# A change to a kernel

A Trainium2 kernel in Tile for eight cores. Each change is traced through the code before it is run; then its result is given, and at the end why.

## The inputs

From the reference program:

~~~python
kernel_name = 'mk_decoder_preln_d1_seqx_r4_030a76'
~~~

The reference program's inputs, by name, type and shape, before any split over the cores:

~~~text
x: bfloat16 [8, 256, 256]
ctx_1024: bfloat16 [8, 77, 256]
L0_attn_Wq: bfloat16 [256, 256]
L0_attn_Wk: bfloat16 [256, 256]
L0_attn_Wv: bfloat16 [256, 256]
L0_attn_Wo: bfloat16 [256, 256]
L0_xattn_Wq: bfloat16 [256, 256]
L0_xattn_bq: bfloat16 [256]
L0_xattn_Wk: bfloat16 [256, 256]
L0_xattn_bk: bfloat16 [256]
L0_xattn_Wv: bfloat16 [256, 256]
L0_xattn_bv: bfloat16 [256]
L0_xattn_Wo: bfloat16 [256, 256]
L0_xattn_bo: bfloat16 [256]
L0_ffn_w1: bfloat16 [1024, 256]
L0_ffn_conv_w: bfloat16 [1024, 1, 3]
L0_ffn_conv_b: bfloat16 [1024]
L0_ffn_w2: bfloat16 [256, 1024]
~~~

## The kernel

This version passes the check below. Lines that stand in the diff are not repeated here, as marked.

~~~python
import concourse.bass as bass
import concourse.tile as tile
from concourse import mybir
from concourse.kernels.custom_comms.mesh import tile_mesh_allgather_device
ALU = mybir.AluOpType
ACT = mybir.ActivationFunctionType
AX = mybir.AxisListType
BF = mybir.dt.bfloat16
FH = mybir.dt.float16
F32 = mybir.dt.float32
P = 128
H = 16
# ... lines 13 to 28 stand in the diff
        xs = sb.tile([P, 2, 256], BF, name="xs")
# ... lines 30 to 73 stand in the diff
        F = sb.tile([P, 2, 2, H, 32], FH, name="F")
# ... lines 75 to 86 stand in the diff
        G.memset(wqp[:], 0.0)
        wkp = sb.tile([P, 2, H, 32], BF, name="wkp")
        G.memset(wkp[:], 0.0)
        bqp = sb.tile([1, 2, H, 32], BF, name="bqp")
        G.memset(bqp[:], 0.0)
        v2 = sb.tile([P, H, 17], BF, name="v2")
# ... lines 93 to 176 stand in the diff
                T.matmul(kvp[:, gi], lhsT=F[:, t, 1, 4 * gi:4 * gi + 4, :].rearrange("p h e -> p (h e)"),
                         rhs=vn[:, t, 4 * gi:4 * gi + 4, :].rearrange("p h e -> p (h e)"),
                         start=t == 0, stop=t == 1)
        kvs = sb.tile([P, 4, 68], BF, name="kvs")
        V.tensor_tensor(out=kvs[:], in0=kvp[:], in1=msk[:].rearrange("p g j e -> p g (j e)"), op=ALU.mult)
        G.tensor_copy(out=kv0[:, 0:68], in_=kvs[:, 0])
        acc = [pmt([P, 272]) for _ in range(2)]
        for nt in range(2):
            for gi in range(4):
                if gi == 0:
                    T.matmul(acc[nt][:], lhsT=FT[0][:, 0, nt * P:(nt + 1) * P], rhs=kv0[:], start=True, stop=False,
                             skip_group_check=True)
                else:
                    T.matmul(acc[nt][:, gi * 68:(gi + 1) * 68], lhsT=FT[0][:, gi, nt * P:(nt + 1) * P],
                             rhs=kvs[:, gi], start=False, stop=False, skip_group_check=True)
        for pr in range(8):
            gi, jj = pr // 2, pr % 2
            u = pu.tile([P, 2, 2, 256], F32, name="u")
            for j2 in range(2):
                j = 2 * jj + j2
                for mt in range(2):
                    T.matmul(u[:, j2, mt], lhsT=FT[1][32 * j:32 * j + 18, gi, mt * P:(mt + 1) * P],
                             rhs=FT[0][32 * j:32 * j + 18, gi, :], start=True, stop=True, skip_group_check=True)
# ... lines 200 to 263 stand in the diff
        for dt in range(2):
            T.transpose(out=ps[:, dt, 0:77], in_=ctx[0:77, dt * P:(dt + 1) * P], identity=idb[0:77, 0:77])
        S.copy(out=ctxT[:], in_=ps[:, :, 0:77])
        ps = pmt([P, 2, 4])
        for a in range(2):
            for gi in range(4):
                T.matmul(ps[:, a, gi:gi + 1], lhsT=bqp[:, a, 4 * gi:4 * gi + 4, :].rearrange("p h e -> p (h e)"),
                         rhs=onesr[:, 0:1], start=True, stop=True, skip_group_check=True)
        bcol = sb.tile([P, 2, 4], F32, name="bcol")
        V.tensor_copy(out=bcol[:], in_=ps[:])
        k2T = sb.tile([P, 4, 77], BF, name="k2T")
        ps = pmt([P, 4, 77])
        for gi in range(4):
            for dt in range(2):
                T.matmul(ps[:, gi], lhsT=wkp[:, dt, 4 * gi:4 * gi + 4, :].rearrange("p h e -> p (h e)"),
                         rhs=ctxT[:, dt], start=dt == 0, stop=dt == 1)
        V.tensor_tensor(out=k2T[:], in0=ps[:], in1=bcol[:, 1].unsqueeze(2).to_broadcast([P, 4, 77]), op=ALU.add)
        ps = pmt([P, 256])
        for dt in range(2):
# ... lines 283 to 288 stand in the diff
            for g2 in range(2):
                gi = 2 * gp + g2
                for dt in range(2):
                    T.matmul(ps[:, g2], lhsT=wqp[:, dt, 4 * gi:4 * gi + 4, :].rearrange("p h e -> p (h e)"),
                             rhs=x1T[:, dt], start=dt == 0, stop=dt == 1)
            V.tensor_tensor(out=q2T[:, 2 * gp:2 * gp + 2], in0=ps[:],
                            in1=bcol[:, 0, 2 * gp:2 * gp + 2].unsqueeze(2).to_broadcast([P, 2, 256]), op=ALU.add)
        acc2 = [pmt([P, 272]) for _ in range(2)]
        for gp in range(2):
            for jj in range(2):
                u = pu.tile([P, 2, 2, 256], F32, name="u")
                for j2 in range(2):
                    j = 2 * jj + j2
                    for g2 in range(2):
                        gi = 2 * gp + g2
                        T.matmul(u[0:77, j2, g2], lhsT=k2T[32 * j:32 * j + 16, gi, :],
                                 rhs=q2T[32 * j:32 * j + 16, gi, :], start=True, stop=True, skip_group_check=True)
                pt = wk.tile([P, 2, 2, 256], BF, name="pt")
                S.activation(out=pt[0:77], in_=u[0:77], func=ACT.Exp, scale=0.25)
                for j2 in range(2):
                    for g2 in range(2):
                        h = 4 * (2 * gp + g2) + 2 * jj + j2
# ... lines 311 to 316 stand in the diff
            rec = wk.tile([P, 4, 4, 1], F32, name="rec2")
            V.reciprocal(out=rec[:], in_=a3[:, :, :, 16:17])
            V.tensor_tensor(out=a2[:, :, :, t].rearrange("p h j e -> p j h e"), in0=a3[:, :, :, 0:16],
                            in1=rec[:].to_broadcast([P, 4, 4, 16]), op=ALU.mult)
        a2T = sb.tile([P, 8, 4, 16], BF, name="a2T")
        ps = pmt([P, 4, P], BF)
# ... lines 323 to 442 stand in the diff
~~~

## The check

Each version is built for the chip and then run in the instruction-level simulator with its race detector on. The run must end, and the outputs must be finite and agree with the reference within bounds. A version can fail by a data race, a semaphore race, a deadlock, NaN or inf, wrong values, a read of memory that it has not written, or a refusal by the build. The simulator fills memory that was never written with NaN and refuses most reads of bytes that still belong to an earlier tile. Tile gives a tile its slot at its first write; tiles of one tag take their slots in the order in which the code first writes them, while other ready work may be reordered; a deadlock over slots is found when the kernel is built.

## Change 1, to the kernel above

~~~diff
--- before.py
+++ after.py
@@ -13,16 +13,18 @@
 MAGIC = 12582912.0
 def input_shard_spec():
     b = (("core_a", "core_b", "hbm"), None, None)
-    return {"x": b, "ctx_1024": b}
+    return {"x": b, "ctx_1024": b, "L0_ffn_w1": b[:2], "L0_ffn_w2": (None, b[0]), "L0_ffn_conv_w": b}
 def kernel(tc, ins, outs):
     nc = tc.nc
     out = outs[0]
     V, S, G, T = nc.vector, nc.scalar, nc.gpsimd, nc.tensor
+    GROUPS = [list(range(8))]
     with (
         tc.sbuf_pool(name="sb", bufs=1) as sb,
         tc.sbuf_pool(name="wk", bufs=2) as wk,
+        tc.psum_pool(name="px", bufs=1) as px,
         tc.psum_pool(name="pu", bufs=2) as pu,
-        tc.psum_pool(name="pm", bufs=4) as pm,
+        tc.psum_pool(name="pm", bufs=3) as pm,
     ):
         def pmt(shape, dt=F32):
             return pm.tile(shape, dt, name="m")
@@ -30,44 +32,39 @@
         nc.sync.dma_start(out=xs[:], in_=ins["x"][0].rearrange("(t p) d -> p t d", p=P))
         wn = sb.tile([P, 3, 2, 256], BF, name="wn")
         for i, nm in enumerate(["L0_attn_Wq", "L0_attn_Wk", "L0_attn_Wv"]):
-            eng = nc.scalar if i == 1 else nc.sync
-            eng.dma_start(out=wn[:, i], in_=ins[nm].rearrange("(t p) d -> p t d", p=P))
-        won = sb.tile([P, 2, 256], BF, name="won")
-        nc.scalar.dma_start(out=won[:], in_=ins["L0_attn_Wo"].rearrange("(t p) d -> p t d", p=P))
+            nc.sync.dma_start(out=wn[:, i], in_=ins[nm].rearrange("(t p) d -> p t d", p=P))
+        w1s = sb.tile([P, 256], BF, name="w1s")
+        nc.sync.dma_start(out=w1s[:], in_=ins["L0_ffn_w1"][:, :])
+        w2s = sb.tile([P, 2, P], BF, name="w2s")
+        nc.sync.dma_start(out=w2s[:], in_=ins["L0_ffn_w2"].rearrange("(t p) j -> p t j", p=P))
         ctx = sb.tile([P, 256], BF, name="ctx")
         nc.sync.dma_start(out=ctx[0:77, :], in_=ins["ctx_1024"][0])
+        won = sb.tile([P, 2, 256], BF, name="won")
+        nc.sync.dma_start(out=won[:], in_=ins["L0_attn_Wo"].rearrange("(t p) d -> p t d", p=P))
         xw = {}
+        for nm in ["Wk", "Wv", "Wq"]:
+            xw[nm] = sb.tile([P, 2, 256], BF, name="x" + nm)
+            nc.sync.dma_start(out=xw[nm][:], in_=ins["L0_xattn_" + nm].rearrange("(t p) d -> p t d", p=P))
         wop = sb.tile([P, 8, 256], BF, name="wop")
         for j in range(4):
-            nc.scalar.dma_start(out=wop[32 * j:32 * j + 32], in_=ins["L0_xattn_Wo"].rearrange("(l r) d -> r l d", r=32))
-        for nm in ["Wq", "Wk", "Wv"]:
-            xw[nm] = sb.tile([P, 2, 256], BF, name="x" + nm)
-            nc.sync.dma_start(out=xw[nm][:], in_=ins["L0_xattn_" + nm].rearrange("(t p) d -> p t d", p=P))
+            nc.sync.dma_start(out=wop[32 * j:32 * j + 32], in_=ins["L0_xattn_Wo"].rearrange("(l r) d -> r l d", r=32))
+        cw = sb.tile([P, 3], BF, name="cw")
+        nc.gpsimd.dma_start(out=cw[:], in_=ins["L0_ffn_conv_w"].rearrange("p a k -> p (a k)"))
         xb = sb.tile([1, 4, 256], BF, name="xb")
         for i, nm in enumerate(["bq", "bk", "bv", "bo"]):
             nc.gpsimd.dma_start(out=xb[:, i], in_=ins["L0_xattn_" + nm].rearrange("(a d) -> a d", a=1))
-        w1n = sb.tile([P, 8, 256], BF, name="w1n")
-        nc.sync.dma_start(out=w1n[:], in_=ins["L0_ffn_w1"].rearrange("(t p) d -> p t d", p=P))
-        w2n = sb.tile([P, 2, 1024], BF, name="w2n")
-        nc.sync.dma_start(out=w2n[:], in_=ins["L0_ffn_w2"].rearrange("(t p) d -> p t d", p=P))
-        cw = sb.tile([P, 8, 3], BF, name="cw")
-        nc.gpsimd.dma_start(out=cw[:], in_=ins["L0_ffn_conv_w"].rearrange("(t p) a k -> p t (a k)", p=P))
         cb = sb.tile([1, 1024], BF, name="cb")
         nc.gpsimd.dma_start(out=cb[:], in_=ins["L0_ffn_conv_b"].rearrange("(a d) -> a d", a=1))
+        eps = sb.tile([P, 1], F32, name="eps")
+        V.memset(eps[:], 1e-5)
+        junk = sb.tile([P, 1], F32, name="junk")
+        S.activation(out=junk[:], in_=eps[:], func=ACT.Sqrt)
         idb = sb.tile([P, P], BF, name="idb")
         V.memset(idb[:], 0.0)
         G.affine_select(out=idb[:], in_=idb[:], compare_op=ALU.not_equal, fill=1.0, base=0,
                         pattern=[[-1, P]], channel_multiplier=1)
         idh = sb.tile([P, P], FH, name="idh")
         V.tensor_copy(out=idh[:], in_=idb[:])
-        onesf = sb.tile([P, P], F32, name="onesf")
-        V.memset(onesf[:], 1.0)
-        onesr = sb.tile([1, 256], BF, name="onesr")
-        V.memset(onesr[:], 1.0)
-        eps = sb.tile([P, 1], F32, name="eps")
-        V.memset(eps[:], 1e-5)
-        nhalf = sb.tile([P, 1], F32, name="nhalf")
-        V.memset(nhalf[:], -0.5)
         sgn2 = sb.tile([P, 2, H], F32, name="sgn2")
         V.memset(sgn2[:, 0], 2.0)
         V.memset(sgn2[:, 1], -2.0)
@@ -75,12 +72,20 @@
         V.memset(F[:], 0.0)
         G.memset(F[:, :, 0, :, 17:19], 1.0)
         G.memset(F[:, :, 1, :, 18:19], 1.0)
+        onesf = sb.tile([P, P], F32, name="onesf")
+        V.memset(onesf[:], 1.0)
+        onesr = sb.tile([1, 256], BF, name="onesr")
+        V.memset(onesr[:], 1.0)
+        nhalf = sb.tile([P, 1], F32, name="nhalf")
+        V.memset(nhalf[:], -0.5)
+        off = sb.tile([P, 1], F32, name="off")
+        V.memset(off[:], -1536.0)
         msk = sb.tile([P, 4, 4, 17], BF, name="msk")
-        V.memset(msk[:], 0.0)
+        G.memset(msk[:], 0.0)
         for j in range(4):
-            V.memset(msk[32 * j:32 * j + 32, :, j, :], -1.0)
+            G.memset(msk[32 * j:32 * j + 32, :, j, :], -1.0)
         kv0 = sb.tile([P, 272], BF, name="kv0")
-        V.memset(kv0[:], 0.0)
+        G.memset(kv0[:], 0.0)
         vn = sb.tile([P, 2, H, 17], BF, name="vn")
         V.memset(vn[:], 1.0)
         wqp = sb.tile([P, 2, H, 32], BF, name="wqp")
@@ -93,84 +98,81 @@
         G.memset(v2[:], 1.0)
         xqT = sb.tile([P, 2, 258], FH, name="xqT")
         G.memset(xqT[:], 0.0)
-        def ln_stats(src, t, nm, use_pool):
+        def stats(src, mv, t):
             st = wk.tile([P, 6], F32, name="st")
             V.bn_stats(out=st[:], in_=src)
-            mv = sb.tile([P, 2], F32, name=f"mv{nm}{t}")
-            V.bn_aggr(out=mv[:], in_=st[:])
-            rs = sb.tile([P, 1], F32, name=f"rs{nm}{t}")
-            if use_pool:
-                ve = wk.tile([P, 1], F32, name="ve")
-                G.tensor_scalar(out=ve[:], in0=mv[:, 1:2], scalar1=1e-5, scalar2=None, op0=ALU.add)
-                G.tensor_tensor(out=rs[:], in0=ve[:], in1=nhalf[:], op=ALU.pow)
-            else:
-                ve = wk.tile([P, 1], F32, name="ve")
-                S.activation(out=ve[:], in_=mv[:, 1:2], func=ACT.Sqrt, bias=eps[:])
-                V.reciprocal(out=rs[:], in_=ve[:])
-            return mv, rs
+            V.bn_aggr(out=mv[:, t], in_=st[:])
+        def inv_std(mv, nm):
+            sd = sb.tile([P, 2], F32, name="sd" + nm)
+            S.activation(out=sd[:], in_=mv[:, :, 1], func=ACT.Sqrt, bias=eps[:])
+            rs = sb.tile([P, 2], F32, name="rs" + nm)
+            V.reciprocal(out=rs[:], in_=sd[:])
+            return rs
+        mva = sb.tile([P, 2, 2], F32, name="mva")
+        for t in range(2):
+            stats(xs[:, t], mva, t)
+        rsa = inv_std(mva, "a")
         xh = sb.tile([P, 2, 256], BF, name="xh")
         for t in range(2):
-            mv, rs = ln_stats(xs[:, t], t, "a", False)
-            V.tensor_scalar(out=xh[:, t], in0=xs[:, t], scalar1=mv[:, 0:1], scalar2=rs[:],
+            V.tensor_scalar(out=xh[:, t], in0=xs[:, t], scalar1=mva[:, t, 0:1], scalar2=rsa[:, t:t + 1],
                             op0=ALU.subtract, op1=ALU.mult)
-        def transpose_rows(src, nblk, ident, dst, name, ev):
-            ps = pmt([P, nblk, 256], src.dtype)
-            for b in range(nblk):
-                for t in range(2):
+        def transpose_rows(src, ident):
+            ps = pmt([P, 2, 256], src.dtype)
+            for t in range(2):
+                for b in range(2):
                     T.transpose(out=ps[:, b, t * P:(t + 1) * P], in_=src[:, t, b * P:(b + 1) * P], identity=ident[:])
-            ev(dst, ps)
+            return ps
         wT = sb.tile([P, 2, 768], BF, name="wT")
-        for dt in range(2):
-            ps = pmt([P, 768], BF)
-            for i in range(3):
+        for i in range(3):
+            ps = pmt([P, 2, 256], BF)
+            for dt in range(2):
                 for ot in range(2):
-                    T.transpose(out=ps[:, i * 256 + ot * P:i * 256 + ot * P + P],
-                                in_=wn[:, i, ot, dt * P:(dt + 1) * P], identity=idb[:])
-            if dt == 0:
-                V.tensor_copy(out=wT[:, dt], in_=ps[:])
-            else:
-                S.copy(out=wT[:, dt], in_=ps[:])
+                    T.transpose(out=ps[:, dt, ot * P:ot * P + P], in_=wn[:, i, ot, dt * P:(dt + 1) * P], identity=idb[:])
+            S.copy(out=wT[:, :, i * 256:(i + 1) * 256], in_=ps[:])
         xT = sb.tile([P, 2, 256], BF, name="xT")
-        transpose_rows(xh, 2, idb, xT, "xT", lambda d, p: V.tensor_copy(out=d[:], in_=p[:]))
+        ps = transpose_rows(xh, idb)
+        V.tensor_copy(out=xT[:], in_=ps[:])
         nrm = sb.tile([P, 2, 2 * H], F32, name="nrm")
+        am1 = sb.tile([P, 2, 2 * H], F32, name="am1")
+        r = sb.tile([P, 2, 2, H], F32, name="r")
         qk_ps = []
         for t in range(2):
             ps = pmt([P, 512])
             for dt in range(2):
                 T.matmul(ps[:], lhsT=xT[:, dt, t * P:(t + 1) * P], rhs=wT[:, dt, 0:512], start=dt == 0, stop=dt == 1)
             qk_ps.append(ps)
+        for t in range(2):
             sq = wk.tile([P, 512], F32, name="sq")
-            S.activation(out=sq[:], in_=ps[:], func=ACT.Square)
+            S.activation(out=sq[:], in_=qk_ps[t][:], func=ACT.Square)
             V.tensor_reduce(out=nrm[:, t], in_=sq[:].rearrange("p (h e) -> p h e", e=16), axis=AX.X, op=ALU.add)
+            V.tensor_scalar(out=am1[:, t], in0=nrm[:, t], scalar1=-1.0, scalar2=None, op0=ALU.add)
+            V.reciprocal(out=r[:, t].rearrange("p a h -> p (a h)"), in_=am1[:, t])
+            g = wk.tile([P, 2, H], F32, name="g")
+            V.tensor_tensor(out=g[:], in0=r[:, t], in1=sgn2[:], op=ALU.mult)
+            S.activation(out=F[:, t, 0, :, 16], in_=r[:, t, 0], func=ACT.Copy, scale=2.0)
+            S.activation(out=F[:, t, 1, :, 16], in_=r[:, t, 1], func=ACT.Copy, scale=2.0, bias=1.0)
+            S.activation(out=F[:, t, 1, :, 17], in_=r[:, t, 1], func=ACT.Copy, scale=2.0)
+            V.tensor_tensor(out=F[:, t, :, :, 0:16],
+                            in0=qk_ps[t][:].rearrange("p (a h e) -> p a h e", a=2, e=16),
+                            in1=g[:].unsqueeze(3).to_broadcast([P, 2, H, 16]), op=ALU.mult)
         for t in range(2):
             ps = pmt([P, 256])
             for dt in range(2):
                 T.matmul(ps[:], lhsT=xT[:, dt, t * P:(t + 1) * P], rhs=wT[:, dt, 512:768], start=dt == 0, stop=dt == 1)
             S.copy(out=vn[:, t, :, 0:16], in_=ps[:].rearrange("p (h e) -> p h e", e=16))
-        am1 = sb.tile([P, 2, 2, H], F32, name="am1")
-        V.tensor_scalar(out=am1[:].rearrange("p t a h -> p t (a h)"), in0=nrm[:], scalar1=-1.0, scalar2=None, op0=ALU.add)
-        r = sb.tile([P, 2, 2, H], F32, name="r")
-        V.reciprocal(out=r[:], in_=am1[:])
-        for t in range(2):
-            g = wk.tile([P, 2, H], F32, name="g")
-            V.tensor_tensor(out=g[:], in0=r[:, t], in1=sgn2[:], op=ALU.mult)
-            V.tensor_tensor(out=F[:, t, :, :, 0:16],
-                            in0=qk_ps[t][:].rearrange("p (a h e) -> p a h e", a=2, e=16),
-                            in1=g[:].unsqueeze(3).to_broadcast([P, 2, H, 16]), op=ALU.mult)
-        G.tensor_scalar(out=F[:, :, 0, :, 16], in0=r[:, :, 0], scalar1=2.0, scalar2=None, op0=ALU.mult)
-        G.tensor_scalar(out=F[:, :, 1, :, 16], in0=r[:, :, 1], scalar1=2.0, scalar2=1.0, op0=ALU.mult, op1=ALU.add)
-        G.tensor_scalar(out=F[:, :, 1, :, 17], in0=r[:, :, 1], scalar1=2.0, scalar2=None, op0=ALU.mult)
         FT = [sb.tile([P, 4, 256], FH, name=f"FT{a}") for a in range(2)]
-        for a in range(2):
-            ps = pmt([P, 4, 256], FH)
-            for gi in range(4):
+        for g2 in range(2):
+            for a in range(2):
+                ps = pmt([P, 2, 256], FH)
                 for t in range(2):
-                    T.transpose(out=ps[:, gi, t * P:(t + 1) * P],
-                                in_=F[:, t, a, 4 * gi:4 * gi + 4, :].rearrange("p h e -> p (h e)"), identity=idh[:])
-            if a == 0:
-                V.tensor_copy(out=FT[a][:], in_=ps[:])
-            else:
-                S.copy(out=FT[a][:], in_=ps[:])
+                    for gi in range(2):
+                        T.transpose(out=ps[:, gi, t * P:(t + 1) * P],
+                                    in_=F[:, t, a, 8 * g2 + 4 * gi:8 * g2 + 4 * gi + 4, :].rearrange("p h e -> p (h e)"),
+                                    identity=idh[:])
+                if a == 0:
+                    V.tensor_copy(out=FT[a][:, 2 * g2:2 * g2 + 2], in_=ps[:])
+                else:
+                    S.copy(out=FT[a][:, 2 * g2:2 * g2 + 2], in_=ps[:])
         kvp = pmt([P, 4, 68])
         for gi in range(4):
             for t in range(2):
@@ -200,64 +202,70 @@
             z = wk.tile([P, 2, 2, 256], FH, name="z")
             zf = z[:].rearrange("p a b n -> p (a b n)")
             uf = u[:].rearrange("p a b n -> p (a b n)")
-            if pr % 2 == 0:
-                up = wk.tile([P, 1024], FH, name="up")
-                V.tensor_scalar(out=up[:], in0=uf, scalar1=0.0, scalar2=None, op0=ALU.max)
-                xx = wk.tile([P, 1024], FH, name="xx")
-                V.scalar_tensor_tensor(out=xx[:], in0=up[:], scalar=2.0, in1=up[:], op0=ALU.add, op1=ALU.mult)
-                S.activation(out=zf, in_=xx[:], func=ACT.Sqrt)
-            else:
+            xx = wk.tile([P, 1024], FH, name="xx")
+            if pr in (0, 4, 7):
                 sq1 = wk.tile([P, 1024], F32, name="sq1")
                 S.activation(out=sq1[:], in_=uf, func=ACT.Square, bias=1.0)
-                sq2 = wk.tile([P, 1024], F32, name="sq2")
-                G.tensor_scalar(out=sq2[:], in0=sq1[:], scalar1=-1.0, scalar2=0.0, op0=ALU.add, op1=ALU.max)
-                S.activation(out=zf, in_=sq2[:], func=ACT.Sqrt)
+                V.tensor_scalar(out=xx[:], in0=sq1[:], scalar1=-1.0, scalar2=0.0, op0=ALU.add, op1=ALU.max)
+            else:
+                up = wk.tile([P, 1024], FH, name="up")
+                up2 = wk.tile([P, 1024], FH, name="up2")
+                V.tensor_scalar(out=up[:], in0=uf, scalar1=0.0, scalar2=None, op0=ALU.max)
+                V.tensor_scalar(out=up2[:], in0=up[:], scalar1=2.0, scalar2=None, op0=ALU.add)
+                eng = G if pr in (1, 3, 5) else V
+                eng.tensor_tensor(out=xx[:], in0=up2[:], in1=up[:], op=ALU.mult)
+            S.activation(out=zf, in_=xx[:], func=ACT.Sqrt)
             for j2 in range(2):
                 h = 4 * gi + 2 * jj + j2
                 for nt in range(2):
                     for mt in range(2):
                         T.matmul(acc[nt][:, h * 17:(h + 1) * 17], lhsT=z[:, j2, mt, nt * P:(nt + 1) * P],
                                  rhs=vn[:, mt, h, :], start=False, stop=mt == 1, skip_group_check=True)
-        def normalize(pst, dst):
-            a3 = pst.rearrange("p (h e) -> p h e", e=17)
-            rec = wk.tile([P, H, 1], F32, name="rec")
-            V.reciprocal(out=rec[:], in_=a3[:, :, 16:17])
-            V.tensor_tensor(out=dst.rearrange("p (h e) -> p h e", e=16), in0=a3[:, :, 0:16],
-                            in1=rec[:].to_broadcast([P, H, 16]), op=ALU.mult)
-        at = sb.tile([P, 2, 256], BF, name="at")
-        for nt in range(2):
-            normalize(acc[nt][:], at[:, nt])
-        atT = sb.tile([P, 2, 256], BF, name="atT")
-        transpose_rows(at, 2, idb, atT, "atT", lambda d, p: V.tensor_copy(out=d[:], in_=p[:]))
+        pa = sb.tile([P, 2], F32, name="pa")
+        V.tensor_reduce(out=pa[:, 0:1], in_=w1s[:], axis=AX.X, op=ALU.add, apply_absolute_value=True)
+        V.tensor_reduce(out=pa[:, 1:2], in_=w2s[:].rearrange("p t j -> p (t j)"), axis=AX.X, op=ALU.add,
+                        apply_absolute_value=True)
+        pall = sb.tile([P, 8, 2], F32, name="pall")
+        tile_mesh_allgather_device(tc, pall[:], pa[:], "R p f -> S p R f", replica_groups=GROUPS)
+        psw = pmt([P, 8, 2])
+        T.matmul(psw[:], lhsT=onesf[:], rhs=pall[:], start=True, stop=True)
+        mw = sb.tile([P, 2], F32, name="mw")
+        V.tensor_reduce(out=mw[:], in_=psw[:].rearrange("p r a -> p a r"), axis=AX.X, op=ALU.add)
+        V.tensor_scalar(out=mw[:], in0=mw[:], scalar1=1.0 / 262144.0, scalar2=1e-5, op0=ALU.mult, op1=ALU.max)
+        thr = sb.tile([P, 2, 2], F32, name="thr")
+        V.tensor_scalar(out=thr[:, 0], in0=mw[:], scalar1=0.5, scalar2=None, op0=ALU.mult)
+        V.tensor_scalar(out=thr[:, 1], in0=mw[:], scalar1=-0.5, scalar2=None, op0=ALU.mult)
+        def ternary(w, a, nm):
+            lo = sb.tile([P, 256], BF, name="lo" + nm)
+            V.tensor_scalar(out=lo[:], in0=w, scalar1=thr[:, 1, a:a + 1], scalar2=None, op0=ALU.is_lt)
+            q = sb.tile([P, 256], BF, name="q" + nm)
+            V.scalar_tensor_tensor(out=q[:], in0=w, scalar=thr[:, 0, a:a + 1], in1=lo[:], op0=ALU.is_gt, op1=ALU.subtract)
+            return q
+        q1 = ternary(w1s[:], 0, "1")
+        q2 = ternary(w2s[:].rearrange("p t j -> p (t j)"), 1, "2")
+        dg = sb.tile([P, 3, P], BF, name="dg")
+        G.tensor_tensor(out=dg[:], in0=idb[:].unsqueeze(1).to_broadcast([P, 3, P]),
+                        in1=cw[:].unsqueeze(2).to_broadcast([P, 3, P]), op=ALU.mult)
+        mine = sb.tile([P, 1024], BF, name="mine")
+        for dt in range(2):
+            ps = pmt([P, 384])
+            T.matmul(ps[:], lhsT=q1[:, dt * P:(dt + 1) * P], rhs=dg[:].rearrange("p k j -> p (k j)"), start=True, stop=True)
+            S.copy(out=mine[:, dt * 384:(dt + 1) * 384], in_=ps[:])
+        ps = pmt([P, 256], BF)
+        for ot in range(2):
+            T.transpose(out=ps[:, ot * P:(ot + 1) * P], in_=q2[:, ot * P:(ot + 1) * P], identity=idb[:])
+        S.copy(out=mine[:, 768:1024], in_=ps[:])
+        wall = sb.tile([P, 8, 1024], BF, name="wall")
+        tile_mesh_allgather_device(tc, wall[:], mine[:], "R p f -> S p R f", replica_groups=GROUPS)
         woT = sb.tile([P, 2, 256], BF, name="woT")
         ps = pmt([P, 2, 256], BF)
         for dt in range(2):
             for ot in range(2):
                 T.transpose(out=ps[:, dt, ot * P:ot * P + P], in_=won[:, ot, dt * P:(dt + 1) * P], identity=idb[:])
         S.copy(out=woT[:], in_=ps[:])
-        x1 = sb.tile([P, 2, 256], BF, name="x1")
-        x1h = sb.tile([P, 2, 256], BF, name="x1h")
-        for t in range(2):
-            ps = pmt([P, 256])
-            for dt in range(2):
-                T.matmul(ps[:], lhsT=atT[:, dt, t * P:(t + 1) * P], rhs=woT[:, dt], start=dt == 0, stop=dt == 1)
-            V.tensor_tensor(out=x1[:, t], in0=ps[:], in1=xs[:, t], op=ALU.add)
-            mv, rs = ln_stats(x1[:, t], t, "b", True)
-            V.tensor_scalar(out=x1h[:, t], in0=x1[:, t], scalar1=mv[:, 0:1], scalar2=rs[:],
-                            op0=ALU.subtract, op1=ALU.mult)
-        x1T = sb.tile([P, 2, 256], BF, name="x1T")
-        def perm_evac(d, p):
-            for dt in range(2):
-                src = p[:, dt].rearrange("p (b l t) -> p t l b", b=16, t=2)
-                dst = d[:, dt].rearrange("p (t l b) -> p t l b", b=16, t=2)
-                if dt == 0:
-                    V.tensor_copy(out=dst, in_=src)
-                else:
-                    S.copy(out=dst, in_=src)
-        transpose_rows(x1h, 2, idb, x1T, "x1T", perm_evac)
-        for dt in range(2):
+        for dt in range(2):
+            G.tensor_copy(out=wkp[:, dt, :, 0:16], in_=xw["Wk"][:, dt].rearrange("p (h e) -> p h e", e=16))
             G.tensor_copy(out=wqp[:, dt, :, 0:16], in_=xw["Wq"][:, dt].rearrange("p (h e) -> p h e", e=16))
-            G.tensor_copy(out=wkp[:, dt, :, 0:16], in_=xw["Wk"][:, dt].rearrange("p (h e) -> p h e", e=16))
         G.tensor_copy(out=bqp[:, :, :, 0:16], in_=xb[:, 0:2].rearrange("p a (h e) -> p a h e", e=16))
         ctxT = sb.tile([P, 2, 77], BF, name="ctxT")
         ps = pmt([P, 2, 78], BF)
@@ -283,6 +291,37 @@
             T.matmul(ps[0:77], lhsT=ctxT[:, dt], rhs=xw["Wv"][:, dt], start=dt == 0, stop=False)
         T.matmul(ps[0:77], lhsT=onesr[:, 0:77], rhs=xb[:, 2], start=False, stop=True)
         S.copy(out=v2[0:77, :, 0:16], in_=ps[0:77].rearrange("p (h e) -> p h e", e=16))
+        xres = px.tile([P, 2, 256], F32, name="xres")
+        for t in range(2):
+            T.matmul(xres[:, t], lhsT=idb[:], rhs=xs[:, t], start=True, stop=False, skip_group_check=True)
+        at = sb.tile([P, 2, 256], BF, name="at")
+        for nt in range(2):
+            a3 = acc[nt][:].rearrange("p (h e) -> p h e", e=17)
+            rec = wk.tile([P, H, 1], F32, name="rec")
+            V.reciprocal(out=rec[:], in_=a3[:, :, 16:17])
+            V.tensor_tensor(out=at[:, nt].rearrange("p (h e) -> p h e", e=16), in0=a3[:, :, 0:16],
+                            in1=rec[:].to_broadcast([P, H, 16]), op=ALU.mult)
+        atT = sb.tile([P, 2, 256], BF, name="atT")
+        ps = transpose_rows(at, idb)
+        V.tensor_copy(out=atT[:], in_=ps[:])
+        mvb = sb.tile([P, 2, 2], F32, name="mvb")
+        for t in range(2):
+            for dt in range(2):
+                T.matmul(xres[:, t], lhsT=atT[:, dt, t * P:(t + 1) * P], rhs=woT[:, dt], start=False, stop=dt == 1,
+                         skip_group_check=True)
+            stats(xres[:, t], mvb, t)
+        rsb = inv_std(mvb, "b")
+        junk2 = sb.tile([P, 1], F32, name="junk2")
+        S.activation(out=junk2[:], in_=rsb[:, 0:1], func=ACT.Exp)
+        x1h = sb.tile([P, 2, 256], BF, name="x1h")
+        for t in range(2):
+            V.tensor_scalar(out=x1h[:, t], in0=xres[:, t], scalar1=mvb[:, t, 0:1], scalar2=rsb[:, t:t + 1],
+                            op0=ALU.subtract, op1=ALU.mult)
+        x1T = sb.tile([P, 2, 256], BF, name="x1T")
+        ps = transpose_rows(x1h, idb)
+        for dt in range(2):
+            V.tensor_copy(out=x1T[:, dt].rearrange("p (t l b) -> p t l b", b=16, t=2),
+                          in_=ps[:, dt].rearrange("p (b l t) -> p t l b", b=16, t=2))
         q2T = sb.tile([P, 4, 256], BF, name="q2T")
         for gp in range(2):
             ps = pmt([P, 2, 256])
@@ -311,6 +350,8 @@
                         for nt in range(2):
                             T.matmul(acc2[nt][:, h * 17:(h + 1) * 17], lhsT=pt[0:77, j2, g2, nt * P:(nt + 1) * P],
                                      rhs=v2[0:77, h, :], start=True, stop=True, skip_group_check=True)
+        junk3 = sb.tile([P, 1], F32, name="junk3")
+        S.activation(out=junk3[0:77], in_=pt[0:77, 1, 1, 0:1], func=ACT.Silu)
         a2 = sb.tile([P, 4, 4, 2, 16], BF, name="a2")
         for t in range(2):
             a3 = acc2[t][:].rearrange("p (j h e) -> p j h e", e=17, j=4)
@@ -323,120 +364,81 @@
         for h4 in range(4):
             T.transpose(out=ps[:, h4], in_=a2[:, h4].rearrange("p j t e -> p (j t e)"), identity=idb[:])
         V.tensor_copy(out=a2T[:].rearrange("p l h b -> p h l b"), in_=ps[:].rearrange("p h (l b) -> p h l b", b=16))
-        def abs_mean(wtile, nm):
-            pa = wk.tile([P, 1], F32, name="pa")
-            V.tensor_reduce(out=pa[:], in_=wtile, axis=AX.X, op=ALU.add, apply_absolute_value=True)
-            ps = pmt([P, 1])
-            T.matmul(ps[:], lhsT=onesf[:], rhs=pa[:], start=True, stop=True)
-            m = sb.tile([P, 1], F32, name="mw" + nm)
-            V.tensor_scalar(out=m[:], in0=ps[:], scalar1=1.0 / 262144.0, scalar2=1e-5, op0=ALU.mult, op1=ALU.max)
-            hi = sb.tile([P, 1], F32, name="hi" + nm)
-            V.tensor_scalar(out=hi[:], in0=m[:], scalar1=0.5, scalar2=None, op0=ALU.mult)
-            lo = sb.tile([P, 1], F32, name="lo" + nm)
-            V.tensor_scalar(out=lo[:], in0=m[:], scalar1=-0.5, scalar2=None, op0=ALU.mult)
-            return m, hi, lo
-        def ternary(wtile, hi, lo, shape, nm):
-            a = sb.tile(shape, BF, name="ta" + nm)
-            G.tensor_scalar(out=a[:], in0=wtile[:], scalar1=hi[:], scalar2=None, op0=ALU.is_gt)
-            b = sb.tile(shape, BF, name="tb" + nm)
-            G.tensor_scalar(out=b[:], in0=wtile[:], scalar1=lo[:], scalar2=None, op0=ALU.is_lt)
-            q = sb.tile(shape, BF, name="tq" + nm)
-            G.tensor_tensor(out=q[:], in0=a[:], in1=b[:], op=ALU.subtract)
-            return q
-        m1, hi1, lo1 = abs_mean(w1n[:].rearrange("p t d -> p (t d)"), "1")
-        q1 = ternary(w1n, hi1, lo1, [P, 8, 256], "1")
-        cwm = sb.tile([P, 8, 3], F32, name="cwm")
-        V.tensor_scalar(out=cwm[:], in0=cw[:], scalar1=m1[:], scalar2=None, op0=ALU.mult)
-        w1T = sb.tile([P, 2, 3, 1024], BF, name="w1T")
-        for jt in range(8):
-            dg = wk.tile([P, 3, P], BF, name="dg")
-            G.tensor_tensor(out=dg[:], in0=idb[:].unsqueeze(1).to_broadcast([P, 3, P]),
-                            in1=cwm[:, jt].unsqueeze(2).to_broadcast([P, 3, P]), op=ALU.mult)
-            for dt in range(2):
-                ps = pmt([P, 3, P])
-                T.matmul(ps[:], lhsT=q1[:, jt, dt * P:(dt + 1) * P], rhs=dg[:], start=True, stop=True)
-                if dt == 0:
-                    V.tensor_copy(out=w1T[:, dt, :, jt * P:(jt + 1) * P], in_=ps[:])
-                else:
-                    S.copy(out=w1T[:, dt, :, jt * P:(jt + 1) * P], in_=ps[:])
-        m2, hi2, lo2 = abs_mean(w2n[:].rearrange("p t d -> p (t d)"), "2")
-        q2 = ternary(w2n, hi2, lo2, [P, 2, 1024], "2")
-        w2T = sb.tile([P, 8, 256], BF, name="w2T")
-        for jg in range(2):
-            ps = pmt([P, 4, 256], BF)
-            for j in range(4):
-                for ot in range(2):
-                    T.transpose(out=ps[:, j, ot * P:(ot + 1) * P],
-                                in_=q2[:, ot, (4 * jg + j) * P:(4 * jg + j + 1) * P], identity=idb[:])
-            if jg == 0:
-                V.tensor_copy(out=w2T[:, 0:4], in_=ps[:])
-            else:
-                S.copy(out=w2T[:, 4:8], in_=ps[:])
-        x2 = sb.tile([P, 2, 256], F32, name="x2")
-        xq = sb.tile([P, 2, 256], FH, name="xq")
-        xps = [pmt([P, 256]) for _ in range(2)]
-        for t in range(2):
-            T.matmul(xps[t][:], lhsT=onesr[:, 0:P], rhs=xb[:, 3], start=True, stop=False, skip_group_check=True)
+        for t in range(2):
+            T.matmul(xres[:, t], lhsT=onesr[:, 0:P], rhs=xb[:, 3], start=False, stop=False, skip_group_check=True)
         for l in range(8):
             for j in range(4):
-                T.matmul(xps[j // 2][64 * (j % 2):64 * (j % 2) + 64], lhsT=a2T[32 * j:32 * j + 32, l].rearrange("p h b -> p (h b)"),
+                T.matmul(xres[64 * (j % 2):64 * (j % 2) + 64, j // 2], lhsT=a2T[32 * j:32 * j + 32, l].rearrange("p h b -> p (h b)"),
                          rhs=wop[32 * j:32 * j + 32, l], start=False, stop=l == 7, skip_group_check=True)
-        for t in range(2):
-            ps = xps[t]
-            V.tensor_tensor(out=x2[:, t], in0=ps[:], in1=x1[:, t], op=ALU.add)
-            mv, rs = ln_stats(x2[:, t], t, "c", True)
-            xn = wk.tile([P, 256], F32, name="xn")
-            V.tensor_scalar(out=xn[:], in0=x2[:, t], scalar1=mv[:, 0:1], scalar2=rs[:], op0=ALU.subtract, op1=ALU.mult)
-            am = wk.tile([P, 1], F32, name="am")
-            V.tensor_reduce(out=am[:], in_=xn[:], axis=AX.X, op=ALU.max, apply_absolute_value=True)
-            V.tensor_scalar(out=am[:], in0=am[:], scalar1=1e-5, scalar2=1.0 / 127.0, op0=ALU.max, op1=ALU.mult)
-            sc = wk.tile([P, 1], F32, name="sc")
-            V.reciprocal(out=sc[:], in_=am[:])
-            rn = wk.tile([P, 256], F32, name="rn")
-            V.tensor_scalar(out=rn[:], in0=xn[:], scalar1=sc[:], scalar2=MAGIC, op0=ALU.mult, op1=ALU.add)
-            V.tensor_scalar(out=xq[:, t], in0=rn[:], scalar1=MAGIC, scalar2=am[:], op0=ALU.subtract, op1=ALU.mult)
-        ps = pmt([P, 2, 256], FH)
-        for b in range(2):
-            for t in range(2):
-                T.transpose(out=ps[:, b, t * P:(t + 1) * P], in_=xq[:, t, b * P:(b + 1) * P], identity=idh[:])
+        mvc = sb.tile([P, 2, 2], F32, name="mvc")
+        xd = sb.tile([P, 2, 256], F32, name="xd")
+        am = sb.tile([P, 2], F32, name="am")
+        for t in range(2):
+            stats(xres[:, t], mvc, t)
+            V.tensor_scalar(out=xd[:, t], in0=xres[:, t], scalar1=mvc[:, t, 0:1], scalar2=None, op0=ALU.subtract)
+            V.tensor_reduce(out=am[:, t:t + 1], in_=xd[:, t], axis=AX.X, op=ALU.max, apply_absolute_value=True)
+        V.tensor_scalar(out=am[:], in0=am[:], scalar1=1e-5 * 1e-5 ** 0.5, scalar2=1.0 / 127.0, op0=ALU.max, op1=ALU.mult)
+        sc = sb.tile([P, 2], F32, name="sc")
+        V.reciprocal(out=sc[:], in_=am[:])
+        ve = sb.tile([P, 2], F32, name="ve")
+        G.tensor_scalar(out=ve[:], in0=mvc[:, :, 1], scalar1=1e-5, scalar2=None, op0=ALU.add)
+        rsc = sb.tile([P, 2], F32, name="rsc")
+        G.tensor_tensor(out=rsc[:], in0=ve[:], in1=nhalf[:].to_broadcast([P, 2]), op=ALU.pow)
+        G.tensor_tensor(out=rsc[:], in0=rsc[:], in1=mw[:, 0:1].to_broadcast([P, 2]), op=ALU.mult)
+        deq = sb.tile([P, 2], F32, name="deq")
+        V.tensor_tensor(out=deq[:], in0=rsc[:], in1=am[:], op=ALU.mult)
+        xr16 = sb.tile([P, 2, 256], FH, name="xr16")
+        xq = sb.tile([P, 2, 256], FH, name="xq")
+        for t in range(2):
+            V.tensor_scalar(out=xr16[:, t], in0=xd[:, t], scalar1=sc[:, t:t + 1], scalar2=1536.0, op0=ALU.mult, op1=ALU.add)
+            V.tensor_scalar(out=xq[:, t], in0=xr16[:, t], scalar1=1536.0, scalar2=deq[:, t:t + 1], op0=ALU.subtract, op1=ALU.mult)
+        ps = transpose_rows(xq, idh)
         V.tensor_copy(out=xqT[:, :, 1:257], in_=ps[:])
+        w1v = wall[:, :, 0:768].rearrange("p r (d k j) -> p r d k j", d=2, k=3)
         y = sb.tile([P, 2, 256], BF, name="y")
+        every = sb.tile([P, 8, 512], BF, name="every")
         for t in range(2):
             hp = pu.tile([P, 1024], F32, name="u")
+            hs = wk.tile([P, 1024], F32, name="hs")
+            a2h = wk.tile([P, 2], F32, name="a2h")
             for hf in range(2):
+                o = hp[:, hf * 512:(hf + 1) * 512]
+                T.matmul(o, lhsT=onesr[:, 0:P], rhs=cb[:, hf * 512:(hf + 1) * 512], start=True, stop=False)
                 n = 0
                 for dt in range(2):
                     for k in range(3):
-                        T.matmul(hp[:, hf * 512:(hf + 1) * 512], lhsT=xqT[:, dt, t * P + k:t * P + k + P],
-                                 rhs=w1T[:, dt, k, hf * 512:(hf + 1) * 512], start=n == 0, stop=False)
                         n += 1
-                T.matmul(hp[:, hf * 512:(hf + 1) * 512], lhsT=onesr[:, 0:P], rhs=cb[:, hf * 512:(hf + 1) * 512],
-                         start=False, stop=True)
-            hs = wk.tile([P, 1024], F32, name="hs")
-            S.activation(out=hs[:], in_=hp[:], func=ACT.Silu)
-            am = wk.tile([P, 1], F32, name="am2")
-            V.tensor_reduce(out=am[:], in_=hs[:], axis=AX.X, op=ALU.max, apply_absolute_value=True)
-            V.tensor_scalar(out=am[:], in0=am[:], scalar1=1e-5, scalar2=1.0 / 127.0, op0=ALU.max, op1=ALU.mult)
-            sc = wk.tile([P, 1], F32, name="sc2")
-            V.reciprocal(out=sc[:], in_=am[:])
+                        T.matmul(o, lhsT=xqT[:, dt, t * P + k:t * P + k + P], rhs=w1v[:, 4 * hf:4 * hf + 4, dt, k],
+                                 start=False, stop=n == 6)
+                S.activation(out=hs[:, hf * 512:(hf + 1) * 512], in_=o, func=ACT.Silu)
+                V.tensor_reduce(out=a2h[:, hf:hf + 1], in_=hs[:, hf * 512:(hf + 1) * 512], axis=AX.X, op=ALU.max,
+                                apply_absolute_value=True)
+            am2 = wk.tile([P, 1], F32, name="am2")
+            V.tensor_tensor(out=am2[:], in0=a2h[:, 0:1], in1=a2h[:, 1:2], op=ALU.max)
+            V.tensor_scalar(out=am2[:], in0=am2[:], scalar1=1e-5, scalar2=1.0 / 127.0, op0=ALU.max, op1=ALU.mult)
+            sc2 = wk.tile([P, 1], F32, name="sc2")
+            V.reciprocal(out=sc2[:], in_=am2[:])
             fs = wk.tile([P, 1], F32, name="fs")
-            V.tensor_scalar(out=fs[:], in0=am[:], scalar1=m2[:], scalar2=None, op0=ALU.mult)
-            rn = wk.tile([P, 1024], F32, name="rn2")
-            V.tensor_scalar(out=rn[:], in0=hs[:], scalar1=sc[:], scalar2=MAGIC, op0=ALU.mult, op1=ALU.add)
-            hq = wk.tile([P, 1024], BF, name="hq")
-            V.tensor_scalar(out=hq[:], in0=rn[:], scalar1=MAGIC, scalar2=127.0, op0=ALU.subtract, op1=ALU.min)
+            G.tensor_tensor(out=fs[:], in0=am2[:], in1=mw[:, 1:2], op=ALU.mult)
+            hq = wk.tile([P, 1024], FH, name="hq")
             hqT = wk.tile([P, 8, P], BF, name="hqT")
-            ps = pmt([P, 8, P], BF)
-            for j in range(8):
-                T.transpose(out=ps[:, j], in_=hq[:, j * P:(j + 1) * P], identity=idb[:])
-            V.tensor_copy(out=hqT[:, 0:4], in_=ps[:, 0:4])
-            S.copy(out=hqT[:, 4:8], in_=ps[:, 4:8])
+            for hf in range(2):
+                V.tensor_scalar(out=hq[:, hf * 512:(hf + 1) * 512], in0=hs[:, hf * 512:(hf + 1) * 512], scalar1=sc2[:],
+                                scalar2=1536.0, op0=ALU.mult, op1=ALU.add)
+                ps = pmt([P, 4, P], FH)
+                for j in range(4):
+                    T.transpose(out=ps[:, j], in_=hq[:, (4 * hf + j) * P:(4 * hf + j + 1) * P], identity=idh[:])
+                if hf == 0:
+                    S.activation(out=hqT[:, 0:4], in_=ps[:], func=ACT.Identity, bias=off[:])
+                else:
+                    V.tensor_scalar(out=hqT[:, 4:8], in0=ps[:], scalar1=-1536.0, scalar2=None, op0=ALU.add)
             po = pmt([P, 256])
             for j in range(8):
-                T.matmul(po[:], lhsT=hqT[:, j], rhs=w2T[:, j], start=j == 0, stop=j == 7)
-            V.scalar_tensor_tensor(out=y[:, t], in0=po[:], scalar=fs[:], in1=x2[:, t], op0=ALU.mult, op1=ALU.add)
-        every = sb.tile([P, 8, 512], BF, name="every")
+                T.matmul(po[:], lhsT=hqT[:, j], rhs=wall[:, j, 768:1024], start=j == 0, stop=j == 7)
+            po_s = wk.tile([P, 256], F32, name="po_s")
+            S.activation(out=po_s[:], in_=po[:], func=ACT.Copy, scale=fs[:])
+            V.tensor_tensor(out=y[:, t], in0=po_s[:], in1=xres[:, t], op=ALU.add)
         tile_mesh_allgather_device(tc, every[:], y[:].rearrange("p t d -> p (t d)"), "R p f -> S p R f",
-                                   replica_groups=[list(range(8))])
+                                   replica_groups=GROUPS)
         nc.sync.dma_start(out=out.rearrange("r (t p) d -> p r t d", p=P),
                           in_=every[:].rearrange("p r (t d) -> p r t d", t=2))
~~~

### Trace

1. The diff, in order.
 - Spec and pools: FFN weights become sharded. `px` gets 1 buffer, `pu` keeps 2, `pm` drops from 4 to 3.
 - Loads: `w1s`, `w2s` and `cw` are per-core slices, and queues move to `nc.sync`.
 - Constants: `off` is new, several memsets move to G, and `junk` preloads Sqrt.
 - LN: `stats` and `inv_std` replace `ln_stats`.
 - `wT`, `F`, `FT`: smaller PSUM tiles, and S fills columns 16 and 17.
 - Attention: new `xx`, `up2`.
 - FFN weight preparation moves up and adds two allgathers (`pall`, `wall`).
 - `x1` and `x2` are replaced by `xres`, one PSUM tile `[P, 2, 256]` F32.
 - FFN: rounding in fp16 with 1536, `hqT`, `po_s`, and the final add from `xres`.

2. PSUM space. `xres` is 2·256·4 = 2048 bytes, one bank. `u` is 4096 bytes, two banks, times 2 = 4. `pm` has at most 2048 bytes per tile, times 3 = 3. The sum is 8 banks, which is exactly the 8 that exist. `hp` is 1024·4 bytes under the tag `u`, so it fits the same slots.

3. Do three `pm` slots deadlock? `qk_ps` holds two until both `F` writes. The `vn` tiles follow those writes in the code and have a third slot besides. Then `kvp` takes one and is freed by `kvs`. `acc` holds two through the attention. `psw`, the `mine` tiles, `woT`, `ctxT`, `bcol`, `k2T` and the `v2` tile pass singly through the third, each with an evacuation that needs no later `pm` tile. `acc` is freed by the two `at` writes before `acc2` is written. No cycle is visible.

4. New names and their writers. `pall` and `wall` are filled by the allgathers before `psw` and the conv read them. `mine` is written at 0:384, 384:768 and 768:1024, which covers 1024. `mw` is written before `thr`, `rsc` and `fs`. `w1v` takes `[P, 4, 128]` per `rhs`, 512 columns, one bank for each half of `hp`. `pt` at `[0:77, 1, 1, 0:1]` was written by the last Exp. `F` is memset in full before its column writes. Nothing is read unwritten here.

5. Operand legality. G reads only SBUF in the new lines: `ve`, `rsc`, `fs`, `dg`, `xx`. The last add has `po_s` in SBUF and `xres` in PSUM, so there is one PSUM tensor input. The transposes of fp16 write an fp16 `ps` with unit step and even runs. These lines are legal.

6. Rounding. `scalar2=1536.0` with `|x·sc| <= 127` lands in 1409..1663, where fp16 has step 1, so the store rounds to an integer. For `hq` the fp16 transpose keeps it, and -1536 (`off` for `hf == 0`, `scalar1` for the other half) removes it before the bf16 write. The weight scale `mw[:, 0:1]` enters through `rsc` and `deq`, so the bias `cb` stays unscaled. The arithmetic agrees with the removed form.

7. Now the bits of `xres`. The opening lines are
 `T.matmul(xres[:, t], lhsT=idb[:], rhs=xs[:, t], start=True, stop=False, skip_group_check=True)` for t = 0 and 1.
 Columns 0..255 belong to t = 0 and 256..511 to t = 1, in one 2 KiB bank, all four quadrants. Does the second start disturb the first group? The Trainium skill's PSUM page states that a `first_mm` matmul clears the written bits of the whole bank on the quadrants it writes, leaving the data alone, and that a later matmul without it overwrites where the bit is clear.
 - t = 0: bits of 0..511 are cleared, then 0..255 are set; data = x rows 0..127.
 - t = 1: bits of 0..511 are cleared again, then 256..511 are set; data = x rows 128..255. Bits of 0..255 are now clear.

8. The next writers are `T.matmul(xres[:, t], lhsT=atT[...], rhs=woT[:, dt], start=False, ...)`.
 - t = 0, dt = 0: the bits are clear, so 0..255 are overwritten and x is lost. The bits become set.
 - t = 0, dt = 1: adds. `xres[:, 0]` = attention output only.
 - t = 1: the bits are set, so both trips add and x stays.
 Could another order of issue save it? If the two starts were exchanged, t = 1 would lose x. If the t = 1 start came after the t = 0 attention, the later `xb` matmul with `start=False` would overwrite the finished t = 0 sum. Every order loses something. In contrast, `acc` uses one start over all 272 columns, and the removed `xps` used one bank per t.

9. Consequence. `stats(xres[:, 0], ...)` and `x1h[:, 0]` use rows without the residual, so the second attention gets wrong queries for 128 tokens. The last line adds `xres[:, 0]`, again without x. The values stay finite: the LN variance has eps, and the attention output is ordinary data.

10. Row tiles in `xres`. The loop `xres[64 * (j % 2):..., j // 2]` with `lhsT=a2T[32 * j:32 * j + 32, l]` puts j = 0 (row strip 0) and j = 2 (row strip 64) on partitions 0..63 of one bank; j = 1 and 3 share 64..127. The removed form put j = 2 and 3 in another bank. The PSUM page says that two TensorE writes from different row tiles into one bank and quadrant can collide, and TensorE's queue order alone does not exclude that. One matmul (j = 1) stands between j = 0 and j = 2. Whether the detector reports this pair depends on overlap that the lines do not settle; it is a possible conflict.

11. Reads of `xres` by V against TensorE writes to the other half: Tile serialises any same-bank pair of two engines within a tensor, so `stats(xres[:, 0])` and the t = 1 matmuls are ordered. That one is closed.

12. Weighing. The clearing of the bits by the second `start=True` happens on every schedule and drops the residual of 128 tokens, an error of the size of x itself. The row-tile pair of step 10 is a lesser possibility and would be reported as a conflict. The forecast is a run that ends with finite but wrong outputs.

Verdict before the run: it gives wrong values (chance of passing: 6 in 100).

### Result

The version failed with a data race.

~~~text
concourse.bass_interp.WorkerRaceCondition: Worker process crashed during simulation: 1 (exit code 1), 2 (exit code 1), 3 (exit code 1), 4 (exit code 1), 5 (exit code 1), 6 (exit code 1), 7 (exit code 1), 8 (exit code 1)
Worker 1 raised bass_rust.PsumBankConflict: PSUM bank conflict (core 0): PE WRITE(xres_569) and the earlier PE WRITE(xres_569) both use PSUM bank 0, partitions 0-31, and nothing orders them: the earlier instruction is PE instruction #521 and engine PE is only synchronized with PE instructions through #519. PSUM collision: two Tensor Engine matmuls from different row tiles (stationary operands at SBUF partitions 0 and 64, tiling mode 32x64) write the same PSUM bank quadrant (partitions 0-63 and 0-63) without ordering. The PE array runs different row tiles of one tiling mode concurrently; on trn [cut]
Prior Instruction I-707 :  PE Matmult wait:S[DMAHW3_88]>=32 out=[dt.float32@xres_569_set:[[512, 64], [1, 256]]] in=[dt.bfloat16@wop_129_set:[[2048, 32], [1, 256]], dt.bfloat16@a2T_698_set:[[512, 32], [1, 64]]] start_tensor_calc=False stop_tensor_calc=False tile_size=(32, 64) tile_position=(0, 0) ldweights=False  layer=timed_kernel
Current Instruction I-709 :  PE Matmult wait:S[DMAHW5_88]>=32 out=[dt.float32@xres_569_set+256:[[512, 64], [1, 256]]] in=[dt.bfloat16@wop_129_set+131072:[[2048, 32], [1, 256]], dt.bfloat16@a2T_698_set+32768:[[512, 32], [1, 64]]] start_tensor_calc=False stop_tensor_calc=False tile_size=(32, 64) tile_position=(64, 0) ldweights=False  layer=timed_kernel
Prior Instruction Traceback:
File "kernel.py", line 371, in kernel
T.matmul(xres[64 * (j % 2):64 * (j % 2) + 64, j // 2], lhsT=a2T[32 * j:32 * j + 32, l].rearrange("p h b -> p (h b)"),
~~~

## Trying a fix

Step 10 found it: I-707 (j = 0, row strip 0) and I-709 (j = 2, row strip 64) write partitions 0-63 of `xres_569`. Two banks, one per t, cure this; that also cures steps 7 and 8. The second comes from `pm`, since 8 banks are in use.

~~~diff
--- before.py
+++ after.py
@@ -292,7 +292,7 @@
         T.matmul(ps[0:77], lhsT=onesr[:, 0:77], rhs=xb[:, 2], start=False, stop=True)
         S.copy(out=v2[0:77, :, 0:16], in_=ps[0:77].rearrange("p (h e) -> p h e", e=16))
-        xres = px.tile([P, 2, 256], F32, name="xres")
-        for t in range(2):
-            T.matmul(xres[:, t], lhsT=idb[:], rhs=xs[:, t], start=True, stop=False, skip_group_check=True)
+        xres = [px.tile([P, 256], F32, name="xres"), pmt([P, 256])]
+        for t in range(2):
+            T.matmul(xres[t][:], lhsT=idb[:], rhs=xs[:, t], start=True, stop=False, skip_group_check=True)
         at = sb.tile([P, 2, 256], BF, name="at")
         for nt in range(2):
@@ -308,7 +308,7 @@
         for t in range(2):
             for dt in range(2):
-                T.matmul(xres[:, t], lhsT=atT[:, dt, t * P:(t + 1) * P], rhs=woT[:, dt], start=False, stop=dt == 1,
+                T.matmul(xres[t][:], lhsT=atT[:, dt, t * P:(t + 1) * P], rhs=woT[:, dt], start=False, stop=dt == 1,
                          skip_group_check=True)
-            stats(xres[:, t], mvb, t)
+            stats(xres[t][:], mvb, t)
         rsb = inv_std(mvb, "b")
         junk2 = sb.tile([P, 1], F32, name="junk2")
@@ -316,5 +316,5 @@
         x1h = sb.tile([P, 2, 256], BF, name="x1h")
         for t in range(2):
-            V.tensor_scalar(out=x1h[:, t], in0=xres[:, t], scalar1=mvb[:, t, 0:1], scalar2=rsb[:, t:t + 1],
+            V.tensor_scalar(out=x1h[:, t], in0=xres[t][:], scalar1=mvb[:, t, 0:1], scalar2=rsb[:, t:t + 1],
                             op0=ALU.subtract, op1=ALU.mult)
         x1T = sb.tile([P, 2, 256], BF, name="x1T")
@@ -366,8 +366,8 @@
         V.tensor_copy(out=a2T[:].rearrange("p l h b -> p h l b"), in_=ps[:].rearrange("p h (l b) -> p h l b", b=16))
         for t in range(2):
-            T.matmul(xres[:, t], lhsT=onesr[:, 0:P], rhs=xb[:, 3], start=False, stop=False, skip_group_check=True)
+            T.matmul(xres[t][:], lhsT=onesr[:, 0:P], rhs=xb[:, 3], start=False, stop=False, skip_group_check=True)
         for l in range(8):
             for j in range(4):
-                T.matmul(xres[64 * (j % 2):64 * (j % 2) + 64, j // 2], lhsT=a2T[32 * j:32 * j + 32, l].rearrange("p h b -> p (h b)"),
+                T.matmul(xres[j // 2][64 * (j % 2):64 * (j % 2) + 64], lhsT=a2T[32 * j:32 * j + 32, l].rearrange("p h b -> p (h b)"),
                          rhs=wop[32 * j:32 * j + 32, l], start=False, stop=l == 7, skip_group_check=True)
         mvc = sb.tile([P, 2, 2], F32, name="mvc")
@@ -375,6 +375,6 @@
         am = sb.tile([P, 2], F32, name="am")
         for t in range(2):
-            stats(xres[:, t], mvc, t)
-            V.tensor_scalar(out=xd[:, t], in0=xres[:, t], scalar1=mvc[:, t, 0:1], scalar2=None, op0=ALU.subtract)
+            stats(xres[t][:], mvc, t)
+            V.tensor_scalar(out=xd[:, t], in0=xres[t][:], scalar1=mvc[:, t, 0:1], scalar2=None, op0=ALU.subtract)
             V.tensor_reduce(out=am[:, t:t + 1], in_=xd[:, t], axis=AX.X, op=ALU.max, apply_absolute_value=True)
         V.tensor_scalar(out=am[:], in0=am[:], scalar1=1e-5 * 1e-5 ** 0.5, scalar2=1.0 / 127.0, op0=ALU.max, op1=ALU.mult)
@@ -438,5 +438,5 @@
             po_s = wk.tile([P, 256], F32, name="po_s")
             S.activation(out=po_s[:], in_=po[:], func=ACT.Copy, scale=fs[:])
-            V.tensor_tensor(out=y[:, t], in0=po_s[:], in1=xres[:, t], op=ALU.add)
+            V.tensor_tensor(out=y[:, t], in0=po_s[:], in1=xres[t][:], op=ALU.add)
         tile_mesh_allgather_device(tc, every[:], y[:].rearrange("p t d -> p (t d)"), "R p f -> S p R f",
                                    replica_groups=GROUPS)
~~~

Each bank then gets two row strips on separate quadrants and one start, so neither the collision nor the lost residual remains. PSUM stays at 8 banks. The new risk is slots: `xres[1]` holds one of three `pm` slots to the end, and `acc2` needs the other two. `q2T` has freed those before, and `a2` frees them before the next tile, so no cycle appears. Later errors in the allgathers or the rounding could still show. Chance of passing: 83 in 100.

The patched version passed the check.

The pass confirms that with one bank per t neither the reported conflict nor wrong values appear; the patched version was not run on a chip. The patch cures the fault and adds no waits between the row strips. It gives up one `pm` slot, which `xres[1]` holds from the residual matmul to the last add, and with it room for later tiles to overlap. The ten edits were tested only together.

## Why change 1 failed

The rule that decides the case stands in the message and on the Trainium skill's PSUM page: TensorE writes from different row tiles of one tiling mode into one bank and quadrant need an order, even at disjoint columns. Before the change `xps[j // 2]` kept the two strips in separate banks.

A chip is exposed to this too: the page measured error 1004 for such pairs at four or more fp32 columns; these have 256.

The trace in hindsight. Steps 10 and 12 went wrong. Step 10 found the very pair and the protection in the removed `xps`, then left it at "a possible conflict" because reporting "depends on overlap that the lines do not settle". The check looks for a missing order, not for an observed overlap, and the j = 1 matmul between the two is not a wait.

Step 1 calls `xx` new, though the removed branch for even `pr` already wrote a tile of that name; nothing in the result turns on it.

Step 12 also ranked by certainty alone. A race stops the simulation at the matmul, while wrong values show only when outputs are compared.

The second fault, in steps 7 and 8, stands by the PSUM page. Its effect was never seen, as the race ended the run before any outputs were compared. The patched version does not have it, since each t has its own bank.

To carry over. When separate PSUM accumulators are merged into one bank, list each matmul's row strip (start partition of `lhsT`) against its output quadrants. Two unordered row strips of one tiling mode in one bank and quadrant are a conflict even at disjoint columns, and a second `start=True` there clears the first group's bits.
